# Start-up and second-sequence layernorm pipeline rescheduled (early K/Q groups, wider staging for x and h), and the last window's xr mix moved to another engine

A Trainium2 kernel in raw Bass for eight cores, reviewed for correctness before it was run.

## The reference

~~~python
import numpy as np
import jax
import jax.numpy as jnp
def _softmax(x, axis=-1):
    return jax.nn.softmax(x, axis=axis)
def _gelu(x):
    return jax.nn.gelu(x, approximate=True)
def _silu(x):
    return jax.nn.silu(x)
def _sigmoid(x):
    return jax.nn.sigmoid(x)
def _layernorm(x, axis=-1, eps=1e-5):
    m = jnp.mean(x, axis=axis, keepdims=True)
    v = jnp.var(x, axis=axis, keepdims=True)
    return (x - m) / jnp.sqrt(v + eps)
def _scatter_add(tgt, idx, src, axis=0):
    return tgt.at[idx].add(src)
def _segment_sum(src, seg, n):
    return jax.ops.segment_sum(src, seg, n)
kernel_name = 'mk_seq_preln_d1_jaxref_1024_8910de'
def setup_inputs(seed: int = 0):
    np.random.seed(seed)
    _w = jnp.asarray
    def _L0_attn_setup():
        import math
        import jax, jax.numpy as jnp
        import numpy as np
        N_HEADS = 16
        D_EMBED = 1024
        key = jax.random.key(seed)
        ks = jax.random.split(key, 5)
        b, l, d = (2, 2048, D_EMBED)
        return {'x': jax.random.normal(ks[0], (b, l, d), dtype=jnp.float32), 'w_in': jax.random.normal(ks[1], (3 * d, d), dtype=jnp.float32) * 0.02, 'b_in': jax.random.normal(ks[2], (3 * d,), dtype=jnp.float32) * 0.02, 'w_out': jax.random.normal(ks[3], (d, d), dtype=jnp.float32) * 0.02, 'b_out': jax.random.normal(ks[4], (d,), dtype=jnp.float32) * 0.02}
    _L0_attn_in = _L0_attn_setup()
    def _L0_ffn_setup():
        import jax, jax.numpy as jnp
        import numpy as np
        DIM = 1024
        def _reference_tuple_inner(x, W_r, W_k, W_v, mu_r, mu_k):
            B, T, C = x.shape
            x_prev = jnp.concatenate([jnp.zeros((B, 1, C), x.dtype), x[:, :-1, :]], axis=1)
            xr = mu_r * x + (1.0 - mu_r) * x_prev
            xk = mu_k * x + (1.0 - mu_k) * x_prev
            r = jax.nn.sigmoid(jnp.einsum('btc,dc->btd', xr, W_r))
            k = jnp.einsum('btc,dc->btd', xk, W_k)
            k_act = jnp.square(jax.nn.relu(k))
            out = r * jnp.einsum('btc,dc->btd', k_act, W_v)
            new_state = x[:, -1, :]
            return (out, new_state)
        key = jax.random.key(seed)
        ks = jax.random.split(key, 6)
        B, T, C = (8, 2048, DIM)
        x = jax.random.normal(ks[0], (B, T, C), dtype=jnp.float32)
        s = 1.0 / np.sqrt(C)
        W_r = jax.random.uniform(ks[1], (C, C), jnp.float32, -s, s)
        W_k = jax.random.uniform(ks[2], (C, C), jnp.float32, -s, s)
        W_v = jax.random.uniform(ks[3], (C, C), jnp.float32, -s, s)
        mu_r = jax.random.uniform(ks[4], (C,), jnp.float32)
        mu_k = jax.random.uniform(ks[5], (C,), jnp.float32)
        return {'x': x, 'W_r': W_r, 'W_k': W_k, 'W_v': W_v, 'mu_r': mu_r, 'mu_k': mu_k}
    _L0_ffn_in = _L0_ffn_setup()
    _d = {
        "L0_attn_x": _L0_attn_in["x"],
        "L0_attn_w_in": _L0_attn_in["w_in"],
        "L0_attn_b_in": _L0_attn_in["b_in"],
        "L0_attn_w_out": _L0_attn_in["w_out"],
        "L0_attn_b_out": _L0_attn_in["b_out"],
        "L0_ffn_W_r": _L0_ffn_in["W_r"],
        "L0_ffn_W_k": _L0_ffn_in["W_k"],
        "L0_ffn_W_v": _L0_ffn_in["W_v"],
        "L0_ffn_mu_r": _L0_ffn_in["mu_r"],
        "L0_ffn_mu_k": _L0_ffn_in["mu_k"],
    }
    _x0 = _d["L0_attn_x"]
    _d["L0_attn_x"] = jax.random.normal(jax.random.fold_in(jax.random.key(seed), 1), (16, 2048, 1024), dtype=_x0.dtype)
    del _x0
    return _d
def reference(L0_attn_x, L0_attn_w_in, L0_attn_b_in, L0_attn_w_out, L0_attn_b_out, L0_ffn_W_r, L0_ffn_W_k, L0_ffn_W_v, L0_ffn_mu_r, L0_ffn_mu_k):
    def _L0_attn_ref(x, w_in, b_in, w_out, b_out):
        import math
        import jax, jax.numpy as jnp
        import numpy as np
        N_HEADS = 16
        D_EMBED = 1024
        b, l, d = x.shape
        h = N_HEADS
        scale = 1.0 / math.sqrt(d // h)
        x_proj = (x @ w_in.T + b_in).reshape(b, l, h, -1)
        q, k, v = jnp.split(x_proj, 3, axis=-1)
        att = jnp.einsum('blhd,bmhd->blmh', q, k) * scale
        att = jax.nn.softmax(att, axis=2)
        opt = jnp.einsum('blmh,blhd->blhd', att, v).reshape(b, l, d)
        return opt @ w_out.T + b_out
    def _L0_ffn_ref(x, W_r, W_k, W_v, mu_r, mu_k):
        import jax, jax.numpy as jnp
        import numpy as np
        DIM = 1024
        def _reference_tuple_inner(x, W_r, W_k, W_v, mu_r, mu_k):
            B, T, C = x.shape
            x_prev = jnp.concatenate([jnp.zeros((B, 1, C), x.dtype), x[:, :-1, :]], axis=1)
            xr = mu_r * x + (1.0 - mu_r) * x_prev
            xk = mu_k * x + (1.0 - mu_k) * x_prev
            r = jax.nn.sigmoid(jnp.einsum('btc,dc->btd', xr, W_r))
            k = jnp.einsum('btc,dc->btd', xk, W_k)
            k_act = jnp.square(jax.nn.relu(k))
            out = r * jnp.einsum('btc,dc->btd', k_act, W_v)
            new_state = x[:, -1, :]
            return (out, new_state)
        return _reference_tuple_inner(x, W_r, W_k, W_v, mu_r, mu_k)[0]
    x = L0_attn_x
    x = x + _L0_attn_ref(_layernorm(x, axis=-1), L0_attn_w_in, L0_attn_b_in, L0_attn_w_out, L0_attn_b_out)
    x = x + _L0_ffn_ref(_layernorm(x, axis=-1), L0_ffn_W_r, L0_ffn_W_k, L0_ffn_W_v, L0_ffn_mu_r, L0_ffn_mu_k)
    return x
~~~

## The kernel before

This version passed the check below.

~~~python
import numpy as np
import ml_dtypes
import concourse.bass as bass
import concourse.mybir as mybir
from concourse.bass_utils import run_bass_kernel_spmd
from contextlib import ExitStack
F32 = mybir.dt.float32
BF16 = mybir.dt.bfloat16
AF = mybir.ActivationFunctionType
OP = mybir.AluOpType
NH, DH, C, T = 16, 64, 1024, 2048
NCH = 8
NSEQ = 2
NWIN = 8
BIG = 3.0e38
EPS = 1e-5
RT_HALF = 0.7071067811865476
WIDX = {m: 2 * i for i, m in enumerate(("K", "Q", "V", "O", "F", "R", "G"))}
CAST_ORDER = (4, 5, 6, 7, 0, 8, 9, 10, 12, 11, 13, 2, 3, 1)
N_DIRECT = 4
HX, HR = 2, 3
HEAD = 12
def k_slot(s, c):
    return c if s == 0 else (8 + c if c < 4 else c - 4)
def pair_no(w, d, lt):
    return 32 * w + 4 * d + lt
def window_groups(w):
    at = {i: [] for i in range(64)}
    def put(i, *item):
        at[i].append(item)
    if w == 0:
        for d in range(7):
            for b in range(4):
                put(8 * d + b, "grp", "K", 0, d + 1, b)
            put(8 * d + 4, "grp", "Q", 0, d + 1, 0)
        for d in range(8):
            put(56 + d, "grp", "Q", 1, d, 0)
        for i in range(14):
            put(4 * i + 3, "cast", CAST_ORDER[i])
        for t in range(16):
            put(max(4 * t - 4, 0), "xl", 16 + t)
            put(4 * t + 2, "ln1", 16 + t)
            put(min(4 * t + 4, 63), "norm", "ln1", 16 + t)
    if w > 0:
        post_groups(put, w - 1, 2 if w == 4 else 0)
        if w < 7 and w != 4:
            for d in range(8):
                put(54 + d, "grp", "Q", w + 1, d, 0)
        if w == 1:
            put(0, "hT", HR, 1, 1, w)
            put(8, "hT", 0, 1, 0, w)
            for c in range(4):
                put((8, 9, 18, 19)[c], "grp", "K", 1, c, 1)
                put(20 + c, "grp", "K", 1, c, 0)
            put(26, "hT", 0, 0, 2, w)
        elif w == 2:
            put(0, "hT", HR, 1, 3, w)
            put(8, "hT", 1, 1, 2, w)
            for c in range(4):
                put((8, 9, 18, 19)[c], "grp", "K", 1, c, 3)
                put(20 + c, "grp", "K", 1, c, 2)
            put(26, "hT", 1, 0, 3, w)
        elif w == 3:
            put(8, "hT", 0, 1, 0, w)
        elif w == 4:
            put(0, "hT", HX, 1, 2, w)
            put(0, "hT", HR, 1, 3, w)
            put(8, "hT", 1, 1, 1, w)
            for i, (c, b) in zip((8, 9) + tuple(range(18, 32)),
                                 [(c, b) for b in (2, 3, 0, 1) for c in range(4, 8)]):
                put(i, "grp", "K", 1, c, b)
            for d in range(8):
                put(56 + d, "grp", "Q", 5, d, 0)
        elif w in (5, 6):
            put(8, "hT", (w - 1) % 2, 1, w - 3, w)
    for lt in range(4):
        put(56 + lt, "xload", w, lt)
        put(60 + lt, "xb", w, lt)
    return at
def post_groups(put, w, late):
    put(1, "alpha", w)
    for half in range(2):
        for lt in range(4):
            put(4 * half + lt, "grp", "V", w, half, lt)
    for lt in range(4):
        for half in range(2):
            put(10 + 2 * lt + half, "grp", "O", w, half, lt)
        put(12 + 2 * lt, "ln2", w, lt)
        put(14 + 2 * lt, "norm", "ln2", w, lt)
    turn = {0: 20, 1: 20, 3: 24, 7: 19}.get(w, 15)
    for lt in range(4):
        put(max(turn, 15 + 2 * lt) if w < 7 else 21, "mixk", w, lt)
    for lt in range(4):
        put(max(turn, 22), "mixr", w, lt)
    for c in range(8):
        put(30 + late + c, "grp", "F", w, c, 0)
    for half in range(2):
        for lt in range(4):
            put(38 + late + 8 * half + 2 * lt, "grp", "R", w, half, lt)
            put(39 + late + 8 * half + 2 * lt, "grp", "G", w, half, lt)
def build_order():
    order = [("xl", n) for n in range(HEAD)]
    for n in range(16):
        order.append(("ln1", n))
        if n >= 1:
            order.append(("norm", "ln1", n - 1))
            if n - 1 + HEAD < 16:
                order.append(("xl", n - 1 + HEAD))
        if n >= 2:
            order.append(("turn", n - 2))
    order.append(("norm", "ln1", 15))
    order.append(("turn", 14))
    order.append(("turn", 15))
    pend = []
    def add(item):
        if item[0] == "grp":
            while pend:
                order.append(("ev",) + pend.pop(0))
            order.append(item)
            pend.append(item[1:])
        else:
            order.append(item)
    for g in (("K", 0, 0, 0), ("Q", 0, 0, 0), ("K", 0, 0, 1), ("K", 0, 0, 2), ("K", 0, 0, 3)):
        add(("grp",) + g)
    for w in range(NWIN):
        at = window_groups(w)
        for i in range(64):
            p, mh = 32 * w + i // 2, i % 2
            order.append(("score", p, mh))
            while pend:
                order.append(("ev",) + pend.pop(0))
            order.append(("rowb", p, mh))
            if mh == 0 and p > 0:
                order.append(("exp", 2 * p - 1))
            if mh == 1:
                order.append(("exp", 2 * p))
            for item in at[i]:
                add(item)
    while pend:
        order.append(("ev",) + pend.pop(0))
    order.append(("exp", 511))
    tail = {i: [] for i in range(64)}
    post_groups(lambda i, *item: tail[i].append(item), 7, 0)
    for i in range(64):
        while pend:
            order.append(("ev",) + pend.pop(0))
        for item in tail[i]:
            add(item)
    while pend:
        order.append(("ev",) + pend.pop(0))
    return order
def group_weight(kind, a, b, c):
    if kind in ("K", "Q"):
        return WIDX[kind] + b // 4
    if kind == "F":
        return WIDX[kind] + b // 4
    return WIDX[kind] + b
def group_block(kind, a, b, c):
    if kind == "K":
        return (a, c)
    return (a // 4, a % 4)
def plan():
    order = build_order()
    gno, wslot, loads = {}, {}, []
    slots = [[None, -1], [None, -1], [None, -1]]
    hbuf = {(0, b): [b, 0] for b in range(4)}
    hcount = [0, 0, 0, 0]
    pe_done = [-1, -1, -1, -1]
    hwait, hready = {}, {}
    mixwait = {}
    for item in order:
        if item[0] == "grp":
            g = len(gno)
            gno[item[1:]] = g
            q = group_weight(*item[1:])
            hit = [i for i in range(3) if slots[i][0] == q]
            if hit:
                i = hit[0]
            else:
                i = min(range(3), key=lambda j: slots[j][1])
                loads.append((q, i, slots[i][1]))
                slots[i][0] = q
            slots[i][1] = g
            n_in_slot = sum(1 for ld in loads if ld[1] == i)
            wslot[item[1:]] = (i, n_in_slot)
            if item[1] in ("K", "Q", "V"):
                buf, n = hbuf[group_block(*item[1:])]
                hready[item[1:]] = (buf, n)
                pe_done[buf] = g
            elif item[1] == "F":
                pe_done[HX] = g
            elif item[1] == "R":
                pe_done[HR] = g
        elif item[0] == "hT":
            _, buf, s, b, _w = item
            for key in [k for k, v in hbuf.items() if v[0] == buf]:
                del hbuf[key]
            hcount[buf] += 1
            hbuf[(s, b)] = [buf, hcount[buf]]
            hwait[item] = (pe_done[buf], hcount[buf])
        elif item[0] == "mixk":
            mixwait[item] = (pe_done[HX], pe_done[HR])
            for key in [k for k, v in hbuf.items() if v[0] in (HX, HR)]:
                del hbuf[key]
    out = [("wfirst", 0), ("wfirst", 1)]
    by_group = {}
    for n, (q, i, g) in enumerate(loads):
        if g >= 0:
            by_group.setdefault(g, []).append(n)
    g = -1
    for item in order:
        out.append(item)
        if item == ("ln1", 9):
            out.append(("wload", 0))
        if item == ("ln1", 12):
            out.append(("wload", 1))
        if item == ("score", 2, 0):
            out.append(("wload", 2))
        if item[0] == "grp":
            g += 1
            for n in by_group.get(g, []):
                out.append(("wload", n))
    return out, gno, wslot, loads, hwait, hready, mixwait
def build_program():
    nc = bass.Bass("TRN2", target_bir_lowering=False)
    x_in = nc.dram_tensor("x_in", [NSEQ, T, C], F32, kind="ExternalInput")
    wpk = nc.dram_tensor("wpk", [14, 128, 4096], F32, kind="ExternalInput")
    cols_in = nc.dram_tensor("cols_in", [128, 32], F32, kind="ExternalInput")
    ident_in = nc.dram_tensor("ident_in", [128, 128], BF16, kind="ExternalInput")
    rows_in = nc.dram_tensor("rows_in", [128, 2048], F32, kind="ExternalInput")
    out_tm = nc.dram_tensor("out_tm", [NSEQ, T, C], F32, kind="ExternalOutput")
    hscr = nc.dram_tensor("hscr", [NSEQ, T, C], BF16, kind="Internal")
    wscr = nc.dram_tensor("wscr", [14, 128, 4096], BF16, kind="Internal")
    ctx = ExitStack()
    A = ctx.enter_context
    def sb(name, cols, dt):
        return A(nc.sbuf_tensor(name, [128, cols], dt))
    kb = sb("kb", 12 * 2048, BF16)
    qb = sb("qb", 9 * 512, BF16)
    srow = sb("srow", 3 * 2048, F32)
    wbuf = sb("wbuf", 3 * 4096, BF16)
    hts = [sb("hT0", 4096, BF16), sb("hT1", 4096, BF16), sb("xkT", 4096, BF16), sb("xrT", 4096, BF16)]
    xkT, xrT = hts[HX], hts[HR]
    optT = sb("optT", 4096, BF16)
    h2T = sb("h2T", 8 * 528, BF16)
    xs = [sb("x_ln0", 1024, F32), sb("x_ln1", 1024, F32)] + [sb("x_r%d" % i, 1024, F32) for i in range(4)]
    xr_ = xs[2:]
    head_x = [t[:, :] for t in xr_ + xs[:2]] + [srow[:, i * 1024:(i + 1) * 1024] for i in range(6)]
    hb = sb("hb", 4 * 1024, BF16)
    tmp = sb("tmp", 4 * 512, F32)
    opb = sb("opb", 4 * 512, BF16)
    ident = sb("ident", 128, BF16)
    rows = sb("rows", 2048, F32)
    cols = sb("cols", 32, F32)
    bq8 = sb("bq8", 8, F32)
    zb = sb("zb", 128, F32)
    rz = sb("rz", 64, F32)
    alpha = sb("alpha", 128, F32)
    nm = sb("nm", 8, F32)
    st = sb("st", 4 * 12, F32)
    mv = sb("mv", 4 * 2, F32)
    rs_t = sb("rs_t", 4 * 4, F32)
    half_neg = sb("half_neg", 1, F32)
    sg = [A(nc.psum_tensor("sg%d" % i, [128, 1024], F32)) for i in range(3)]
    pacc = [A(nc.psum_tensor("pacc%d" % i, [128, 512], F32)) for i in range(2)]
    order, gno, wslot, loads, hwait, hready, mixwait = plan()
    def sem(name):
        return A(nc.semaphore(name))
    s_const = sem("cols_loaded")
    s_bias = sem("rows_loaded")
    s_w0 = [sem("w_first%d" % i) for i in range(2)]
    s_turn = sem("tile_turned")
    s_tv = sem("turned_out_dve")
    s_ta = sem("turned_out_act")
    s_m7 = sem("scaled_made_dve")
    s_head = [sem("x_head%d" % i) for i in range(HEAD)]
    s_x = [sem("x_loaded%d" % i) for i in range(6)]
    s_w = [sem("w_loaded%d" % i) for i in range(3)]
    s_wd = [sem("w_cast_in%d" % i) for i in range(3)]
    s_cast = [sem("w_cast%d" % i) for i in range(14)]
    s_hst = [sem("h_stored%d" % i) for i in range(4)]
    s_tr = [sem("h_turned%d" % i) for i in range(4)]
    s_hT = [sem("hT_loaded%d" % i) for i in range(4)]
    s_opt = [sem("opt_turned%d" % i) for i in range(4)]
    s_out = [sem("out_stored%d" % i) for i in range(4)]
    s_grp = sem("grp_done")
    BF = [sem("bank_free0"), sem("bank_free1")]
    s_sc = sem("scores_done")
    s_row = sem("row_half_out")
    s_exp = sem("exp_done")
    s_bn = sem("stats_step")
    s_mv = sem("moments_made")
    s_rstd = sem("rstd_step")
    s_norm = sem("norm_made")
    s_al = sem("alpha_step")
    s_vp = sem("opt_made")
    s_xb = sem("bias_added")
    s_prev = sem("prev_made")
    s_d = sem("diff_made")
    s_m = sem("scaled_made")
    s_xk = sem("xk_made")
    s_xr = sem("xr_made")
    s_ka = sem("ka_made")
    s_fin = sem("sum_made")
    s_ini = sem("init_made")
    block = A(nc.Block())
    def ev(g):
        return BF[g % 2], g // 2 + 1
    norm_no, tr_cnt, st_cnt = {}, {}, {}
    ntr, nst = [0] * 4, [0] * 4
    hb_free, tr_of, st_of = {}, {}, {}
    for item in order:
        if item[0] in ("ln1", "ln2"):
            n = len(norm_no)
            norm_no[item] = n
            hb_free[n] = (ntr[n % 4], nst[n % 4])
            if item[0] == "ln2":
                ntr[n % 4] += 1
                tr_of[n] = ntr[n % 4]
            if item[0] == "ln1" and item[1] >= 8:
                nst[n % 4] += 1
                st_of[n] = nst[n % 4]
    x_cnt, xs_n = {}, [0] * 6
    for item in order:
        if item[0] == "xl":
            if item[1] < 16:
                x_cnt[item] = (item[1] % HEAD, item[1] // HEAD + 1)
            else:
                xs_n[item[1] % 2] += 1
                x_cnt[item] = (item[1] % 2, xs_n[item[1] % 2])
        elif item[0] == "xload":
            xs_n[2 + item[2]] += 1
            x_cnt[item] = (2 + item[2], xs_n[2 + item[2]])
    n_direct = [sum(1 for ld in loads[:N_DIRECT] if ld[1] == i) for i in range(3)]
    def ln1_x(n):
        i, cnt = x_cnt[("xl", n)]
        return (head_x[i], s_head[i], 16 * cnt) if n < 16 else (xs[i][:, :], s_x[i], 16 * cnt)
    def wt(label, m, lo, n):
        o = wslot[label][0] * 4096 + m * 512 + lo
        return wbuf[:, o:o + n]
    def s_rows(r, mh):
        o = (r % 3) * 2048 + mh * 1024
        return srow[:, o:o + 1024]
    def turned(n):
        return sg[n % 3][:, 0:512].bitcast(BF16)
    def tb(i):
        return tmp[:, i * 512:(i + 1) * 512]
    def h2(hf, lt, shift):
        o = 16 + lt * 128 + shift
        return h2T.rearrange("p (m c) -> p m c", m=8)[:, 4 * hf:4 * hf + 4, o:o + 128]
    def tile3(t, hf, lt):
        return t.rearrange("p (m c) -> p m c", m=8)[:, 4 * hf:4 * hf + 4, lt * 128:(lt + 1) * 128]
    def tail_t(hf):
        return srow[:, hf * 512:(hf + 1) * 512].rearrange("p (m c) -> p m c", m=4)
    def tmix(hf):
        return tb(2 + hf).rearrange("p (m c) -> p m c", m=4)
    def mu3(o, hf):
        return cols[:, o + 4 * hf:o + 4 * hf + 4].unsqueeze(2).to_broadcast([128, 4, 128])
    bv = rows[:, 0:1024]
    bo = rows[:, 1024:2048]
    @block.tensor
    def _(e):
        for item in order:
            kind = item[0]
            if kind == "score":
                _, p, mh = item
                w, d, lt = p // 32, (p % 32) // 4, p % 4
                if lt == 0:
                    need = [gno[("K", w // 4, d, 2 * mh)], gno[("K", w // 4, d, 2 * mh + 1)], gno[("Q", w, d, 0)]]
                    for g in need:
                        e.wait_ge(*ev(g))
                n = 2 * p + mh
                if n > 0:
                    e.wait_ge(s_row, 2 * n - 1)
                qo = ((8 * w + d) % 9) * 512 + lt * 128
                ko = k_slot(w // 4, d) * 2048 + mh * 1024
                for h in range(2):
                    for ab in range(2):
                        r0 = ab * 64
                        mm = e.matmul(sg[(2 * n + ab) % 3][:, h * 512:(h + 1) * 512],
                                      qb[r0:r0 + 64, qo:qo + 128],
                                      kb[r0:r0 + 64, ko + h * 512:ko + (h + 1) * 512],
                                      start=True, stop=True, tile_position=(r0, 0))
                        if h == 1:
                            mm.then_inc(s_sc, 1)
            elif kind == "turn":
                n = item[1]
                if n == 0:
                    e.wait_ge(s_const, 32)
                e.wait_ge(s_norm, n + 1)
                if n >= 3:
                    k = n - 3
                    e.wait_ge(s_ta if k % 2 else s_tv, k // 2 + 1)
                for m in range(8):
                    mm = e.transpose(turned(n)[:, m * 128:(m + 1) * 128],
                                     hb[:, (n % 4) * 1024 + m * 128:(n % 4) * 1024 + (m + 1) * 128], ident[:, :])
                mm.then_inc(s_turn, 1)
            elif kind == "grp":
                label = item[1:]
                what, a, b, c = label
                g = gno[label]
                i, n = wslot[label]
                if g < 5:
                    e.wait_ge(s_w0[i], 16)
                elif n <= n_direct[i]:
                    e.wait_ge(s_wd[i], 16 * n)
                else:
                    e.wait_ge(s_w[i], 16 * (n - n_direct[i]))
                if what in ("K", "Q", "V"):
                    buf, nh = hready[label]
                    if nh == 0:
                        e.wait_ge(s_tv, 2 * buf + 2)
                        e.wait_ge(s_ta, 2 * buf + 2)
                    else:
                        e.wait_ge(s_hT[buf], 16 * nh)
                    src = hts[buf]
                elif what == "O":
                    e.wait_ge(s_opt[c], 32 * (a + 1))
                elif what == "F":
                    e.wait_ge(s_xk, 8 * (a + 1))
                elif what == "R":
                    e.wait_ge(s_xr, 8 * (a + 1))
                elif what == "G":
                    e.wait_ge(s_ka, 8 * (a + 1))
                if g >= 2:
                    e.wait_ge(*ev(g - 2))
                po = pacc[g % 2][:, :]
                for m in range(8):
                    if what in ("K", "Q"):
                        lhs, rhs = wt(label, m, (b % 4) * 128, 128), src[:, m * 512:(m + 1) * 512]
                    elif what == "F":
                        lhs, rhs = wt(label, m, (b % 4) * 128, 128), xkT[:, m * 512:(m + 1) * 512]
                    else:
                        t = {"V": hts[hready[label][0]] if what == "V" else None, "O": optT, "R": xrT, "G": optT}[what]
                        lhs, rhs = t[:, m * 512 + c * 128:m * 512 + (c + 1) * 128], wt(label, m, 0, 512)
                    mm = e.matmul(po, lhs, rhs, start=(m == 0), stop=(m == 7))
                mm.then_inc(s_grp, 1)
    @block.vector
    def _(e):
        for item in order:
            kind = item[0]
            if kind in ("score", "rowb"):
                _, p, mh = item
                n = 2 * p + mh
                for ab in ((0,) if kind == "score" else (1,)):
                    r = 2 * p + ab
                    e.wait_ge(s_sc, 2 * n + ab + 1)
                    col = nm[:, (r % 4) * 2 + mh:(r % 4) * 2 + mh + 1]
                    src = sg[(2 * n + ab) % 3][:, :]
                    if mh == 0:
                        if r >= 3:
                            e.wait_ge(s_exp, r - 2)
                        e.tensor_scalar(s_rows(r, 0), src, 1.0, BIG, op0=OP.mult, op1=OP.min,
                                        accum_out=col).then_inc(s_row, 1)
                    else:
                        e.wait_ge(s_row, 4 * p + ab + 1)
                        e.tensor_scalar(s_rows(r, 1), src, 1.0, nm[:, (r % 4) * 2:(r % 4) * 2 + 1],
                                        op0=OP.mult, op1=OP.min, accum_out=col).then_inc(s_row, 1)
            elif kind in ("ln1", "ln2"):
                n = norm_no[item]
                j = n % 4
                if kind == "ln1":
                    src, sem_x, cnt = ln1_x(item[1])
                    e.wait_ge(sem_x, cnt)
                else:
                    _, w, lt = item
                    e.wait_ge(*ev(gno[("O", w, 0, lt)]))
                    e.wait_ge(*ev(gno[("O", w, 1, lt)]))
                    src = xr_[lt]
                if n >= 4:
                    e.wait_ge(s_norm, n - 3)
                e.bn_stats(st[:, j * 12:j * 12 + 6], src[:, 0:512]).then_inc(s_bn, 1)
                e.bn_stats(st[:, j * 12 + 6:j * 12 + 12], src[:, 512:1024]).then_inc(s_bn, 1)
                e.wait_ge(s_bn, 2 * n + 2)
                e.bn_aggr(mv[:, 2 * j:2 * j + 2], st[:, j * 12:(j + 1) * 12]).then_inc(s_mv, 1)
            elif kind == "turn" and item[1] % 2 == 0:
                n = item[1]
                e.wait_ge(s_turn, n + 1)
                e.tensor_copy(hts[n // 4].rearrange("p (m c) -> p m c", m=8)[:, :, (n % 4) * 128:(n % 4 + 1) * 128],
                              turned(n).rearrange("p (m c) -> p m c", m=8)).then_inc(s_tv, 1)
            elif kind == "mixk" and item[1] == 7:
                _, w, lt = item
                e.wait_ge(s_prev, w + 1)
                e.wait_ge(s_xr, 8 * w)
                e.wait_ge(s_grp, max(mixwait[item]) + 1)
                e.wait_ge(s_tr[lt], 16 * tr_of[norm_no[("ln2", w, lt)]])
                for hf in range(2):
                    e.tensor_tensor(tile3(xrT, hf, lt), h2(hf, lt, 0), h2(hf, lt, -1), op=OP.subtract).then_inc(s_d, 1)
                for hf in range(2):
                    e.wait_ge(s_d, 8 * w + 2 * lt + hf + 1)
                    if lt > 0:
                        e.wait_ge(s_xk, 8 * w + 2 * lt + hf - 1)
                    e.tensor_tensor(tail_t(hf), tile3(xrT, hf, lt), mu3(16, hf), op=OP.mult).then_inc(s_m7, 1)
                for hf in range(2):
                    e.wait_ge(s_m7, 2 * lt + hf + 1)
                    e.tensor_tensor(tile3(xkT, hf, lt), tail_t(hf), h2(hf, lt, -1), op=OP.add).then_inc(s_xk, 1)
            elif kind == "alpha":
                w = item[1]
                e.wait_ge(s_exp, 64 * (w + 1))
                if w >= 2:
                    e.wait_ge(s_vp, 8 * (w - 1))
                z = zb[:, (w % 2) * 64:(w % 2) * 64 + 64]
                e.reciprocal(rz[:, :], z).then_inc(s_al, 1)
                e.wait_ge(s_al, 2 * w + 1)
                e.tensor_tensor(alpha[:, (w % 2) * 64:(w % 2) * 64 + 64], z, rz[:, :],
                                op=OP.mult).then_inc(s_al, 1)
            elif kind == "ev":
                label = item[1:]
                what, a, b, c = label
                g = gno[label]
                if what == "V":
                    k = 4 * b + c
                    if k >= 4:
                        e.wait_ge(s_vp, 8 * a + k - 3)
                    elif a > 0:
                        e.wait_ge(s_fin, 8 * a)
                    e.wait_ge(s_grp, g + 1)
                    if a == 0 and k == 0:
                        e.wait_ge(s_bias, 16)
                    e.tensor_tensor(tb(k % 4), pacc[g % 2][:, :], bv[:, b * 512:(b + 1) * 512],
                                    op=OP.add).then_inc(BF[g % 2], 1)
                elif what == "O":
                    e.wait_ge(s_xb, 4 * a + c + 1)
                    e.wait_ge(s_grp, g + 1)
                    xh = xr_[c][:, b * 512:(b + 1) * 512]
                    e.tensor_tensor(xh, pacc[g % 2][:, :], xh, op=OP.add).then_inc(BF[g % 2], 1)
                elif what == "G":
                    k = 4 * b + c
                    e.wait_ge(*ev(gno[("R", a, b, c)]))
                    e.wait_ge(s_grp, g + 1)
                    e.scalar_tensor_tensor(tb(k % 4), tb(k % 4), 1.0, pacc[g % 2][:, :],
                                           op0=OP.add, op1=OP.mult).then_inc(BF[g % 2], 1)
    @block.scalar
    def _(e):
        e.wait_ge(s_const, 32)
        e.wait_ge(s_ini, 2)
        for item in order:
            kind = item[0]
            if kind == "exp":
                r = item[1]
                p, ab = r // 2, r % 2
                w, d, lt = p // 32, (p % 32) // 4, p % 4
                e.wait_ge(s_row, 4 * p + 3 + ab)
                zc = (w % 2) * 64 + lt * 16 + 2 * d + ab
                o = (r % 3) * 2048
                e.activation(srow[:, o:o + 2048], srow[:, o:o + 2048], AF.Exp,
                             bias=nm[:, (r % 4) * 2 + 1:(r % 4) * 2 + 2], scale=-1.0,
                             accum_out=zb[:, zc:zc + 1]).then_inc(s_exp, 1)
            elif kind == "turn" and item[1] % 2 == 1:
                n = item[1]
                e.wait_ge(s_turn, n + 1)
                e.activation(hts[n // 4].rearrange("p (m c) -> p m c", m=8)[:, :, (n % 4) * 128:(n % 4 + 1) * 128],
                             turned(n).rearrange("p (m c) -> p m c", m=8), AF.Copy).then_inc(s_ta, 1)
            elif kind == "norm":
                n = norm_no[item[1:]]
                j = n % 4
                src = ln1_x(item[2])[0] if item[1] == "ln1" else xr_[item[3]]
                if 4 <= n < 20:
                    e.wait_ge(s_turn, n - 3)
                if hb_free[n][0]:
                    e.wait_ge(s_tr[j], 16 * hb_free[n][0])
                if hb_free[n][1]:
                    e.wait_ge(s_hst[j], 16 * hb_free[n][1])
                e.wait_ge(s_rstd, 3 * n + 3)
                e.activation(hb[:, j * 1024:(j + 1) * 1024], src[:, :], AF.Identity,
                             bias=rs_t[:, 4 * j + 2:4 * j + 3], scale=rs_t[:, 4 * j + 1:4 * j + 2]).then_inc(s_norm, 1)
            elif kind == "ev":
                label = item[1:]
                what, a, b, c = label
                g = gno[label]
                if what == "K":
                    if a == 1 and b >= 4:
                        e.wait_ge(s_sc, 4 * pair_no(3, b - 4, 3) + 4)
                    e.wait_ge(s_grp, g + 1)
                    o = k_slot(a, b) * 2048 + c * 512
                    e.activation(kb[:, o:o + 512], pacc[g % 2][:, :], AF.Identity,
                                 bias=cols[:, b:b + 1]).then_inc(BF[g % 2], 1)
                elif what == "Q":
                    n = 8 * a + b
                    if n >= 9:
                        e.wait_ge(s_sc, 4 * pair_no((n - 9) // 8, (n - 9) % 8, 3) + 4)
                    e.wait_ge(s_grp, g + 1)
                    e.activation(qb[:, (n % 9) * 512:(n % 9 + 1) * 512], pacc[g % 2][:, :], AF.Identity,
                                 bias=bq8[:, b:b + 1], scale=-0.125).then_inc(BF[g % 2], 1)
                elif what == "F":
                    if b < 2:
                        e.wait_ge(s_vp, 8 * (a + 1))
                    else:
                        e.wait_ge(s_ka, 8 * a + b - 1)
                    e.wait_ge(s_grp, g + 1)
                    e.activation(tb(b % 2), pacc[g % 2][:, :], AF.Relu, scale=RT_HALF).then_inc(BF[g % 2], 1)
                elif what == "R":
                    k = 4 * b + c
                    if k >= 4:
                        e.wait_ge(s_fin, 8 * a + k - 3)
                    elif k >= 2:
                        e.wait_ge(s_xr, 8 * (a + 1))
                    else:
                        e.wait_ge(s_ka, 8 * (a + 1))
                    e.wait_ge(s_grp, g + 1)
                    e.activation(tb(k % 4), pacc[g % 2][:, :], AF.Tanh, scale=0.5).then_inc(BF[g % 2], 1)
    @block.gpsimd
    def _(e):
        e.memset(half_neg[:, :], -0.5).then_inc(s_ini, 1)
        e.memset(bass.AP(h2T, 15, [[8 * 528, 128], [528, 8]]), 0.0).then_inc(s_prev, 1)
        e.wait_ge(s_const, 32)
        e.tensor_scalar(bq8[:, :], cols[:, 8:16], -0.125, None, op0=OP.mult).then_inc(s_ini, 1)
        for item in order:
            kind = item[0]
            if kind == "wfirst":
                q, i, g = loads[item[1]]
                e.dma_start(wbuf[:, i * 4096:(i + 1) * 4096].rearrange("p (m c) -> p m c", m=8)[:, :, 0:128],
                            wpk[q, :, :].rearrange("p (m c) -> p m c", m=8)[:, :, 0:128]).then_inc(s_w0[i], 16)
            elif kind == "wload" and item[1] < 2:
                q, i, g = loads[item[1]]
                e.dma_start(wbuf[:, i * 4096:(i + 1) * 4096].rearrange("p (m c) -> p m c", m=8)[:, :, 128:512],
                            wpk[q, :, :].rearrange("p (m c) -> p m c", m=8)[:, :, 128:512]).then_inc(s_wd[i], 16)
            elif kind == "wload" and item[1] < N_DIRECT:
                q, i, g = loads[item[1]]
                if g >= 0:
                    e.wait_ge(s_grp, g + 1)
                e.dma_start(wbuf[:, i * 4096:(i + 1) * 4096], wpk[q, :, :]).then_inc(s_wd[i], 16)
            elif kind == "cast":
                q = item[1]
                e.dma_start(wscr[q, :, :], wpk[q, :, :]).then_inc(s_cast[q], 16)
            elif kind in ("ln1", "ln2"):
                n = norm_no[item]
                j = n % 4
                if n == 0:
                    e.wait_ge(s_ini, 2)
                if n >= 4:
                    e.wait_ge(s_norm, n - 3)
                e.wait_ge(s_mv, n + 1)
                e.tensor_scalar(rs_t[:, 4 * j:4 * j + 1], mv[:, 2 * j + 1:2 * j + 2], float(EPS), None,
                                op0=OP.add).then_inc(s_rstd, 1)
                e.wait_ge(s_rstd, 3 * n + 1)
                e.tensor_tensor(rs_t[:, 4 * j + 1:4 * j + 2], rs_t[:, 4 * j:4 * j + 1], half_neg[:, :],
                                op=OP.pow).then_inc(s_rstd, 1)
                e.wait_ge(s_rstd, 3 * n + 2)
                e.tensor_scalar(rs_t[:, 4 * j + 2:4 * j + 3], mv[:, 2 * j:2 * j + 1], rs_t[:, 4 * j + 1:4 * j + 2], -1.0,
                                op0=OP.mult, op1=OP.mult).then_inc(s_rstd, 1)
            elif kind == "xb":
                _, w, lt = item
                i, cnt = x_cnt[("xload", w, lt)]
                e.wait_ge(s_x[i], 16 * cnt)
                e.wait_ge(s_bias, 16)
                e.tensor_tensor(xr_[lt][:, :], xr_[lt][:, :], bo, op=OP.add).then_inc(s_xb, 1)
            elif kind == "mixk" and item[1] < 7:
                _, w, lt = item
                if lt == 0:
                    e.wait_ge(s_vp, 8 * (w + 1))
                    e.wait_ge(s_prev, w + 1)
                    if w > 0:
                        e.wait_ge(s_xr, 8 * w)
                if max(mixwait[item]) >= 0:
                    e.wait_ge(s_grp, max(mixwait[item]) + 1)
                e.wait_ge(s_tr[lt], 16 * tr_of[norm_no[("ln2", w, lt)]])
                for hf in range(2):
                    e.tensor_tensor(tile3(xrT, hf, lt), h2(hf, lt, 0), h2(hf, lt, -1), op=OP.subtract).then_inc(s_d, 1)
                for hf in range(2):
                    k = 8 * w + 2 * lt + hf
                    e.wait_ge(s_d, k + 1)
                    if lt > 0:
                        e.wait_ge(s_xk, k - 1)
                    e.tensor_tensor(tmix(hf), tile3(xrT, hf, lt), mu3(16, hf), op=OP.mult).then_inc(s_m, 1)
                for hf in range(2):
                    k = 8 * w + 2 * lt + hf
                    e.wait_ge(s_m, 16 * w + 2 * lt + hf + 1)
                    e.tensor_tensor(tile3(xkT, hf, lt), tmix(hf), h2(hf, lt, -1), op=OP.add).then_inc(s_xk, 1)
            elif kind == "mixr":
                _, w, lt = item
                for hf in range(2):
                    k = 8 * w + 2 * lt + hf
                    if lt > 0:
                        e.wait_ge(s_xr, k - 1)
                    elif w < 7:
                        e.wait_ge(s_xk, 8 * w + 7 + hf)
                    if w == 7:
                        e.wait_ge(s_xk, k + 1)
                    e.tensor_tensor(tmix(hf), tile3(xrT, hf, lt), mu3(24, hf), op=OP.mult).then_inc(s_m, 1)
                for hf in range(2):
                    e.wait_ge(s_m, 16 * w + (8 if w < 7 else 0) + 2 * lt + hf + 1)
                    e.tensor_tensor(tile3(xrT, hf, lt), tmix(hf), h2(hf, lt, -1), op=OP.add).then_inc(s_xr, 1)
                if lt == 3:
                    e.wait_ge(s_xr, 8 * (w + 1))
                    first = bass.AP(h2T, 15, [[8 * 528, 128], [528, 8]])
                    if w % 4 == 3:
                        e.memset(first, 0.0).then_inc(s_prev, 1)
                    else:
                        e.tensor_copy(first, bass.AP(h2T, 527, [[8 * 528, 128], [528, 8]])).then_inc(s_prev, 1)
            elif kind == "ev":
                label = item[1:]
                what, a, b, c = label
                g = gno[label]
                if what == "V":
                    k = 4 * b + c
                    if k == 0:
                        e.wait_ge(s_al, 2 * a + 2)
                    e.wait_ge(*ev(g))
                    n = 8 * a + k
                    if n >= 4:
                        pn = n - 4
                        e.wait_ge(s_opt[pn % 4], 16 * (2 * (pn // 8) + (pn % 8) // 4 + 1))
                    al = alpha[:, (a % 2) * 64 + c * 16 + 8 * b:(a % 2) * 64 + c * 16 + 8 * b + 8]
                    t3 = tb(k % 4).rearrange("p (h d) -> p h d", h=8)
                    o3 = opb[:, (n % 4) * 512:(n % 4 + 1) * 512].rearrange("p (h d) -> p h d", h=8)
                    e.tensor_tensor(o3, t3, al.unsqueeze(2).to_broadcast([128, 8, 64]),
                                    op=OP.mult).then_inc(s_vp, 1)
                elif what == "F":
                    e.wait_ge(*ev(g))
                    if b == 0:
                        e.wait_ge(s_grp, gno[("O", a, 1, 3)] + 1)
                    e.tensor_tensor(optT[:, b * 512:(b + 1) * 512], tb(b % 2), tb(b % 2),
                                    op=OP.mult).then_inc(s_ka, 1)
                elif what == "G":
                    k = 4 * b + c
                    e.wait_ge(*ev(g))
                    xh = xr_[c][:, b * 512:(b + 1) * 512]
                    e.tensor_tensor(xh, tb(k % 4), xh, op=OP.add).then_inc(s_fin, 1)
    @block.sync
    def _(e):
        e.dma_start(cols[:, :], cols_in[:, :]).then_inc(s_const, 16)
        e.dma_start(ident[:, :], ident_in[:, :]).then_inc(s_const, 16)
        for item in order:
            kind = item[0]
            if kind == "xl":
                n = item[1]
                i, cnt = x_cnt[item]
                if HEAD <= n < 16:
                    e.wait_ge(s_norm, n - HEAD + 1)
                elif n in (16, 17):
                    e.wait_ge(s_norm, 6)
                elif n > 17:
                    e.wait_ge(s_norm, n - 1)
                s, t = n // 16, n % 16
                dst, sem_x, cnt = ln1_x(n)
                e.dma_start(dst, x_in[s, t * 128:(t + 1) * 128, :]).then_inc(sem_x, 16)
                if n == 20:
                    e.dma_start(rows[:, :], rows_in[:, :]).then_inc(s_bias, 16)
            elif kind == "wload" and item[1] >= N_DIRECT:
                q, i, g = loads[item[1]]
                e.wait_ge(s_cast[q], 16)
                e.wait_ge(s_grp, g + 1)
                e.dma_start(wbuf[:, i * 4096:(i + 1) * 4096], wscr[q, :, :]).then_inc(s_w[i], 16)
            elif kind == "norm" and item[1] == "ln1":
                n = item[2]
                s, t = n // 16, n % 16
                j = norm_no[item[1:]] % 4
                e.wait_ge(s_norm, norm_no[item[1:]] + 1)
                if n >= 8:
                    e.dma_start(hscr[s, t * 128:(t + 1) * 128, :], hb[:, j * 1024:(j + 1) * 1024]
                                ).then_inc(s_hst[j], 16)
            elif kind == "hT":
                _, buf, s, b, _w = item
                g, cnt = hwait[item]
                for j in range(4):
                    e.wait_ge(s_hst[j], 16 * st_of[norm_no[("ln1", 16 * s + 4 * b + j)]])
                e.wait_ge(s_grp, g + 1)
                e.dma_start_transpose(hts[buf].rearrange("p (m c) -> p m c", m=8)[:, :, :],
                                      hscr[s, b * 512:(b + 1) * 512, :]).then_inc(s_hT[buf], 16)
            elif kind == "norm":
                _, _l, w, lt = item
                n = norm_no[item[1:]]
                j = n % 4
                e.wait_ge(s_norm, n + 1)
                e.wait_ge(s_prev, w + 1)
                o = h2T.rearrange("p (m c) -> p m c", m=8)[:, :, 16 + lt * 128:16 + (lt + 1) * 128]
                e.dma_start_transpose(o, hb[:, j * 1024:(j + 1) * 1024]).then_inc(s_tr[j], 16)
            elif kind == "xload":
                _, w, lt = item
                i, cnt = x_cnt[item]
                if w > 0:
                    e.wait_ge(s_out[lt], 32 * w)
                else:
                    e.wait_ge(s_norm, 16)
                t0 = (w % 4) * 512 + lt * 128
                e.dma_start(xr_[lt][:, :], x_in[w // 4, t0:t0 + 128, :]).then_inc(s_x[i], 16)
            elif kind == "ev":
                label = item[1:]
                what, a, b, c = label
                if what == "V":
                    n = 8 * a + 4 * b + c
                    e.wait_ge(s_vp, n + 1)
                    if a > 0:
                        e.wait_ge(s_grp, gno[("G", a - 1, 1, 3)] + 1)
                    o = optT.rearrange("p (m c) -> p m c", m=8)[:, 4 * b:4 * b + 4, c * 128:(c + 1) * 128]
                    e.dma_start_transpose(o, opb[:, (n % 4) * 512:(n % 4 + 1) * 512]).then_inc(s_opt[c], 16)
                elif what == "G":
                    e.wait_ge(s_fin, 8 * a + 4 * b + c + 1)
                    t0 = (a % 4) * 512 + c * 128
                    e.dma_start(out_tm[a // 4, t0:t0 + 128, b * 512:(b + 1) * 512],
                                xr_[c][:, b * 512:(b + 1) * 512]).then_inc(s_out[c], 16)
        for c in range(4):
            e.wait_ge(s_out[c], 32 * NWIN)
    ctx.close()
    return nc
def _halves(MT):
    return [MT[:, h * 512:(h + 1) * 512].reshape(8, 128, 512).transpose(1, 0, 2).reshape(128, 4096)
            for h in range(2)]
def _host_prep(inputs):
    w_in = np.asarray(inputs["L0_attn_w_in"], np.float32)
    b_in = np.asarray(inputs["L0_attn_b_in"], np.float32)
    perm = [[h * 192 + o + i for h in range(NH) for i in range(64)] for o in (0, 64, 128)]
    mats = [w_in[perm[1]], w_in[perm[0]], w_in[perm[2]],
            np.asarray(inputs["L0_attn_w_out"], np.float32),
            np.asarray(inputs["L0_ffn_W_k"], np.float32),
            np.asarray(inputs["L0_ffn_W_r"], np.float32),
            np.asarray(inputs["L0_ffn_W_v"], np.float32)]
    wpk = np.empty((14, 128, 4096), np.float32)
    for i, m in enumerate(mats):
        wpk[2 * i], wpk[2 * i + 1] = _halves(m.T)
    cols = np.empty((128, 32), np.float32)
    for i, v in enumerate((b_in[perm[1]], b_in[perm[0]],
                           np.asarray(inputs["L0_ffn_mu_k"], np.float32),
                           np.asarray(inputs["L0_ffn_mu_r"], np.float32))):
        cols[:, 8 * i:8 * i + 8] = v.reshape(8, 128).T
    rows = np.empty((128, 2048), np.float32)
    rows[:, 0:1024] = b_in[perm[2]][None, :]
    rows[:, 1024:2048] = np.asarray(inputs["L0_attn_b_out"], np.float32)[None, :]
    return dict(wpk=wpk, cols_in=cols, rows_in=rows, ident_in=np.eye(128, dtype=ml_dtypes.bfloat16))
def kernel(**inputs):
    x = np.asarray(inputs["L0_attn_x"], np.float32)
    shared = _host_prep(inputs)
    nc = build_program()
    in_maps = []
    for core in range(8):
        m = dict(shared)
        m["x_in"] = np.ascontiguousarray(x[core * NSEQ:(core + 1) * NSEQ])
        in_maps.append(m)
    res = run_bass_kernel_spmd(nc, in_maps, core_ids=list(range(8)))
    return np.concatenate([r["out_tm"] for r in res.results], axis=0).astype(np.float32)
if __name__ == "__main__":
    nc = build_program()
    print("built OK")
~~~

## The change

The first K and Q projection groups are issued inside the start-up transpose loop, as soon as each 512-token block has been turned, instead of after all sixteen tiles. Normalised tiles 8 to 15 are staged in the part of `kb` that the second sequence's keys fill only later, so their start-up norms no longer wait for `hb` slots. The second sequence's x tiles rotate over six buffers, `x_ln0`, `x_ln1` and the four residual tiles, and are normalised every third half-step of window 0. In the tail, `mixr` of window 7 runs on the Vector engine with scratch in `srow`, to take it off GpSimd.

~~~diff
--- before.py
+++ after.py
@@ -36,12 +36,15 @@
         for d in range(8):
             put(56 + d, "grp", "Q", 1, d, 0)
         for i in range(14):
             put(4 * i + 3, "cast", CAST_ORDER[i])
+        for t in range(6):
+            put(0, "xl", 16 + t)
         for t in range(16):
-            put(max(4 * t - 4, 0), "xl", 16 + t)
-            put(4 * t + 2, "ln1", 16 + t)
-            put(min(4 * t + 4, 63), "norm", "ln1", 16 + t)
+            put(3 * t + 2, "ln1", 16 + t)
+            put(3 * t + 4, "norm", "ln1", 16 + t)
+            if t + 6 < 16:
+                put(3 * t + 4, "xl", 22 + t)
     if w > 0:
         post_groups(put, w - 1, 2 if w == 4 else 0)
         if w < 7 and w != 4:
             for d in range(8):
@@ -99,19 +102,8 @@
             put(38 + late + 8 * half + 2 * lt, "grp", "R", w, half, lt)
             put(39 + late + 8 * half + 2 * lt, "grp", "G", w, half, lt)
 def build_order():
     order = [("xl", n) for n in range(HEAD)]
-    for n in range(16):
-        order.append(("ln1", n))
-        if n >= 1:
-            order.append(("norm", "ln1", n - 1))
-            if n - 1 + HEAD < 16:
-                order.append(("xl", n - 1 + HEAD))
-        if n >= 2:
-            order.append(("turn", n - 2))
-    order.append(("norm", "ln1", 15))
-    order.append(("turn", 14))
-    order.append(("turn", 15))
     pend = []
     def add(item):
         if item[0] == "grp":
             while pend:
@@ -119,10 +111,21 @@
             order.append(item)
             pend.append(item[1:])
         else:
             order.append(item)
-    for g in (("K", 0, 0, 0), ("Q", 0, 0, 0), ("K", 0, 0, 1), ("K", 0, 0, 2), ("K", 0, 0, 3)):
-        add(("grp",) + g)
+    for n in range(18):
+        if n < 16:
+            order.append(("ln1", n))
+        if 1 <= n < 17:
+            order.append(("norm", "ln1", n - 1))
+            if n - 1 + HEAD < 16:
+                order.append(("xl", n - 1 + HEAD))
+        if n >= 2:
+            order.append(("turn", n - 2))
+            if (n - 2) % 4 == 3:
+                add(("grp", "K", 0, 0, (n - 2) // 4))
+            if n - 2 == 7:
+                add(("grp", "Q", 0, 0, 0))
     for w in range(NWIN):
         at = window_groups(w)
         for i in range(64):
             p, mh = 32 * w + i // 2, i % 2
@@ -325,10 +328,11 @@
         if item[0] == "xl":
             if item[1] < 16:
                 x_cnt[item] = (item[1] % HEAD, item[1] // HEAD + 1)
             else:
-                xs_n[item[1] % 2] += 1
-                x_cnt[item] = (item[1] % 2, xs_n[item[1] % 2])
+                i = (item[1] - 16) % 6
+                xs_n[i] += 1
+                x_cnt[item] = (i, xs_n[i])
         elif item[0] == "xload":
             xs_n[2 + item[2]] += 1
             x_cnt[item] = (2 + item[2], xs_n[2 + item[2]])
     n_direct = [sum(1 for ld in loads[:N_DIRECT] if ld[1] == i) for i in range(3)]
@@ -342,8 +346,12 @@
         o = (r % 3) * 2048 + mh * 1024
         return srow[:, o:o + 1024]
     def turned(n):
         return sg[n % 3][:, 0:512].bitcast(BF16)
+    def hb_tile(n):
+        if 8 <= n < 16:
+            return kb[:, 16384 + (n - 8) * 1024:16384 + (n - 7) * 1024]
+        return hb[:, (n % 4) * 1024:(n % 4 + 1) * 1024]
     def tb(i):
         return tmp[:, i * 512:(i + 1) * 512]
     def h2(hf, lt, shift):
         o = 16 + lt * 128 + shift
@@ -392,9 +400,9 @@
                     k = n - 3
                     e.wait_ge(s_ta if k % 2 else s_tv, k // 2 + 1)
                 for m in range(8):
                     mm = e.transpose(turned(n)[:, m * 128:(m + 1) * 128],
-                                     hb[:, (n % 4) * 1024 + m * 128:(n % 4) * 1024 + (m + 1) * 128], ident[:, :])
+                                     hb_tile(n)[:, m * 128:(m + 1) * 128], ident[:, :])
                 mm.then_inc(s_turn, 1)
             elif kind == "grp":
                 label = item[1:]
                 what, a, b, c = label
@@ -477,8 +485,19 @@
                 n = item[1]
                 e.wait_ge(s_turn, n + 1)
                 e.tensor_copy(hts[n // 4].rearrange("p (m c) -> p m c", m=8)[:, :, (n % 4) * 128:(n % 4 + 1) * 128],
                               turned(n).rearrange("p (m c) -> p m c", m=8)).then_inc(s_tv, 1)
+            elif kind == "mixr" and item[1] == 7:
+                _, w, lt = item
+                for hf in range(2):
+                    if lt > 0:
+                        e.wait_ge(s_xr, 8 * w + 2 * lt + hf - 1)
+                    else:
+                        e.wait_ge(s_xk, 8 * w + 7 + hf)
+                    e.tensor_tensor(tail_t(hf), tile3(xrT, hf, lt), mu3(24, hf), op=OP.mult).then_inc(s_m7, 1)
+                for hf in range(2):
+                    e.wait_ge(s_m7, 8 + 2 * lt + hf + 1)
+                    e.tensor_tensor(tile3(xrT, hf, lt), tail_t(hf), h2(hf, lt, -1), op=OP.add).then_inc(s_xr, 1)
             elif kind == "mixk" and item[1] == 7:
                 _, w, lt = item
                 e.wait_ge(s_prev, w + 1)
                 e.wait_ge(s_xr, 8 * w)
@@ -554,22 +573,27 @@
             elif kind == "norm":
                 n = norm_no[item[1:]]
                 j = n % 4
                 src = ln1_x(item[2])[0] if item[1] == "ln1" else xr_[item[3]]
-                if 4 <= n < 20:
+                if 4 <= n < 8:
                     e.wait_ge(s_turn, n - 3)
-                if hb_free[n][0]:
+                elif 16 <= n < 20:
+                    e.wait_ge(s_turn, n - 11)
+                if n >= 20 and hb_free[n][0]:
                     e.wait_ge(s_tr[j], 16 * hb_free[n][0])
-                if hb_free[n][1]:
+                if n >= 20 and hb_free[n][1]:
                     e.wait_ge(s_hst[j], 16 * hb_free[n][1])
                 e.wait_ge(s_rstd, 3 * n + 3)
-                e.activation(hb[:, j * 1024:(j + 1) * 1024], src[:, :], AF.Identity,
+                e.activation(hb_tile(n), src[:, :], AF.Identity,
                              bias=rs_t[:, 4 * j + 2:4 * j + 3], scale=rs_t[:, 4 * j + 1:4 * j + 2]).then_inc(s_norm, 1)
             elif kind == "ev":
                 label = item[1:]
                 what, a, b, c = label
                 g = gno[label]
                 if what == "K":
+                    if a == 1 and b < 4:
+                        for j in range(4):
+                            e.wait_ge(s_hst[j], 32)
                     if a == 1 and b >= 4:
                         e.wait_ge(s_sc, 4 * pair_no(3, b - 4, 3) + 4)
                     e.wait_ge(s_grp, g + 1)
                     o = k_slot(a, b) * 2048 + c * 512
@@ -666,21 +690,19 @@
                 for hf in range(2):
                     k = 8 * w + 2 * lt + hf
                     e.wait_ge(s_m, 16 * w + 2 * lt + hf + 1)
                     e.tensor_tensor(tile3(xkT, hf, lt), tmix(hf), h2(hf, lt, -1), op=OP.add).then_inc(s_xk, 1)
-            elif kind == "mixr":
+            elif kind == "mixr" and item[1] < 7:
                 _, w, lt = item
                 for hf in range(2):
                     k = 8 * w + 2 * lt + hf
                     if lt > 0:
                         e.wait_ge(s_xr, k - 1)
-                    elif w < 7:
+                    else:
                         e.wait_ge(s_xk, 8 * w + 7 + hf)
-                    if w == 7:
-                        e.wait_ge(s_xk, k + 1)
                     e.tensor_tensor(tmix(hf), tile3(xrT, hf, lt), mu3(24, hf), op=OP.mult).then_inc(s_m, 1)
                 for hf in range(2):
-                    e.wait_ge(s_m, 16 * w + (8 if w < 7 else 0) + 2 * lt + hf + 1)
+                    e.wait_ge(s_m, 16 * w + 8 + 2 * lt + hf + 1)
                     e.tensor_tensor(tile3(xrT, hf, lt), tmix(hf), h2(hf, lt, -1), op=OP.add).then_inc(s_xr, 1)
                 if lt == 3:
                     e.wait_ge(s_xr, 8 * (w + 1))
                     first = bass.AP(h2T, 15, [[8 * 528, 128], [528, 8]])
@@ -729,14 +751,16 @@
                 if HEAD <= n < 16:
                     e.wait_ge(s_norm, n - HEAD + 1)
                 elif n in (16, 17):
                     e.wait_ge(s_norm, 6)
-                elif n > 17:
-                    e.wait_ge(s_norm, n - 1)
+                elif n < 22:
+                    e.wait_ge(s_norm, 16)
+                else:
+                    e.wait_ge(s_norm, n - 5)
                 s, t = n // 16, n % 16
                 dst, sem_x, cnt = ln1_x(n)
                 e.dma_start(dst, x_in[s, t * 128:(t + 1) * 128, :]).then_inc(sem_x, 16)
-                if n == 20:
+                if n == 27:
                     e.dma_start(rows[:, :], rows_in[:, :]).then_inc(s_bias, 16)
             elif kind == "wload" and item[1] >= N_DIRECT:
                 q, i, g = loads[item[1]]
                 e.wait_ge(s_cast[q], 16)
@@ -747,9 +771,9 @@
                 s, t = n // 16, n % 16
                 j = norm_no[item[1:]] % 4
                 e.wait_ge(s_norm, norm_no[item[1:]] + 1)
                 if n >= 8:
-                    e.dma_start(hscr[s, t * 128:(t + 1) * 128, :], hb[:, j * 1024:(j + 1) * 1024]
+                    e.dma_start(hscr[s, t * 128:(t + 1) * 128, :], hb_tile(norm_no[item[1:]])
                                 ).then_inc(s_hst[j], 16)
             elif kind == "hT":
                 _, buf, s, b, _w = item
                 g, cnt = hwait[item]
@@ -764,16 +788,16 @@
                 j = n % 4
                 e.wait_ge(s_norm, n + 1)
                 e.wait_ge(s_prev, w + 1)
                 o = h2T.rearrange("p (m c) -> p m c", m=8)[:, :, 16 + lt * 128:16 + (lt + 1) * 128]
-                e.dma_start_transpose(o, hb[:, j * 1024:(j + 1) * 1024]).then_inc(s_tr[j], 16)
+                e.dma_start_transpose(o, hb_tile(n)).then_inc(s_tr[j], 16)
             elif kind == "xload":
                 _, w, lt = item
                 i, cnt = x_cnt[item]
                 if w > 0:
                     e.wait_ge(s_out[lt], 32 * w)
                 else:
-                    e.wait_ge(s_norm, 16)
+                    e.wait_ge(s_norm, 32)
                 t0 = (w % 4) * 512 + lt * 128
                 e.dma_start(xr_[lt][:, :], x_in[w // 4, t0:t0 + 128, :]).then_inc(s_x[i], 16)
             elif kind == "ev":
                 label = item[1:]
~~~

## The check

The check is the build for the chip, then a run in the instruction-level simulator with its race detector on. The run must end, and the outputs must be finite and agree with the reference within bounds. The ways it can end:

A. it passes
B. a data race: two accesses to the same memory (SBUF, PSUM or DRAM) that nothing orders, a PSUM bank conflict among them
C. a semaphore race: a wait that different increments can meet, or an increment or clear that is not ordered with a wait and can change what the wait sees
D. deadlock or hang: instructions wait on each other for ever, whether the build finds the cycle, the simulator stops, or the run times out
E. NaN or inf turns up in an output or on the way
F. wrong values: finite, but they differ from the reference by more than the check allows
G. a read of memory that was never written or still holds another tile's data, or an access out of bounds
H. the build refuses the kernel: no space, an operand or instruction that the hardware rules do not allow, or a check of the builder such as low-precision accumulation
I. the chip stops the program with an error

## The review, before the run

**`kb` as staging for h (highest risk).** `hb_tile(n)` for n = 8..15 covers columns 16384..24575. These are slots 8..11 of 12, the last ending exactly at 12*2048.
- Sequence 0 uses slots 0..7. The next writer is the ACT eviction of K with a=1, b<4, in windows 1 and 2.
- The PE reads are closed: ACT's own odd turn 15 waited `s_turn` for 16.
- The store reads are closed: norms 20..23 on ACT wait `s_hst[j]` for 48, and the new wait for 32 follows.

**`s_hst` counts (least trusted place).** Stores 8+j, 12+j and 16+j now share `s_hst[j]` with no wait between them, where the old code kept one in flight.
- A wait for 16 or 32 while all three were open could be met by the wrong pair.
- The first waiter is norm 20+j, at 16*3 = 48. It needs all three, and store 20+j is issued only after that norm.
- The later small waits come behind it. ACT has already seen 80 through norms 28..31. Sync waits for 64 at the first `hT` of window 1, before the `hT` that asks for 16.
- So each small wait follows an ordered larger one. Only a detector that ignores this order would object.

**`hb` reuse.** Norms 4..7 wait for turns 0..3. Norms 16..19 reuse slots last read by turns 4..7, and `s_turn, n - 11` gives 5..8. Tiles 4..7 are never stored. From n = 20 the old counts apply; n = 32 waits for 96, the six stores of its slot.

**x buffers.**
- Tiles 16 and 17 replace head tiles 4 and 5 (`s_norm` 6).
- Tiles 18..21 replace 12..15 (`s_norm` 16).
- Tile n≥22 replaces n-6 and waits for n-5, which is the norm of n-6.
- Norm follows `bn_stats` through `s_mv` and `s_rstd`, so the Vector reads are covered.
- Counts per `s_x` slot are 3,3,3,3,2,2. The window-0 `xload` then gets 4,4,3,3 from `x_cnt`, which `xb` uses. Its new wait `s_norm` 32 covers tiles 26, 27, 30 and 31 in the residual buffers.

**Early groups.** The new order is K0, K1, Q, K2, K3, so g = 0..4.
- `g < 5` still names the groups that need only the first 128 weight columns. `loads[0]` is still K and `loads[1]` still Q.
- Group K b waits `s_tv` and `s_ta` for 2b+2, the evictions of tiles 4b..4b+3, which are all placed earlier.
- K0's eviction comes before Q's group on ACT, so Q's wait on `BF[0]` ≥ 1 is met.
- Score 0 overwrites `sg[0]` and `sg[1]`. PE has already waited for 8 and 8 in K3, so turns 13..15 are out.
- The same chain includes norm 15, so `srow` no longer holds live x tiles when row 0 is written.

**Deadlock.** Every engine walks the same list, and each new wait points to an earlier entry. `norm` 16+t stands before `xl` 22+t at half-step 3t+4. The last norm is at 49 and `xload` starts at 56. `rows` at tile 27 still loads before `xb` and V need it.

**`mixr` of window 7 on Vector.**
- All four `mixk` precede it in order.
- For lt=0 it waits `s_xk` 63 and 64, which frees each `tail_t` half. For lt>0 it waits `s_xr` 56+2lt+hf-1, the previous add of that half.
- `s_m7` runs 1..8 in `mixk` and 9..16 here, matching `8 + 2 * lt + hf + 1`.
- `s_xr` ends at 64, as R requires, and Vector has already waited for GpSimd's 56.
- `srow` is free because `alpha` of window 7 waited `s_exp` 512.
- The dropped final `s_prev` increment has no waiter; the maximum waited is 8, from the initial one plus windows 0..6.
- R's write of `tb(2)` and `tb(3)` used to rely on GpSimd's `s_xr`. ACT has itself waited `s_vp` 64 in F, so V's readers are done.

**Numerics and layout.** The dtypes are the same (bf16 staging, fp32 scratch), and so is the arithmetic.

A 88%, B 3%, C 4%, D 2%, E 0.5%, F 1%, G 0.5%, H 0.5%, I 0.5%.

Forecast: A

## The result

The version deadlocked.

~~~text
DeadlockException: Deadlock detected!
simulate(): machine quiescent with 5 timeline(s) still parked — deadlock:
  core 0 I-12345: parked on SemWait { wait: SyncWait { sync_type: semaphore, id: 174, ant_name: Some("rstd_step"), wait_mode: sem_ge_imm, wait_value: Some(3), wait_reg: None }, receive_overhead_ns: 4 }
  core 0 I-14377: parked on SemWait { wait: SyncWait { sync_type: semaphore, id: 173, ant_name: Some("moments_made"), wait_mode: sem_ge_imm, wait_value: Some(1), wait_reg: None }, receive_overhead_ns: 8 }
  core 0 I-16036: parked on SemWait { wait: SyncWait { sync_type: semaphore, id: 175, ant_name: Some("norm_made"), wait_mode: sem_ge_imm, wait_value: Some(16), wait_reg: None }, receive_overhead_ns: 0 }
  core 0 I-47: parked on SemWait { wait: SyncWait { sync_type: semaphore, id: 175, ant_name: Some("norm_made"), wait_mode: sem_ge_imm, wait_value: Some(1), wait_reg: None }, receive_overhead_ns: 12 }
  core 0 I-8139: parked on SemWait { wait: SyncWait { sync_type: semaphore, id: 108, ant_name: Some("x_head0"), wait_mode: sem_ge_imm, wait_value: Some(16), wait_reg: None }, receive_overhead_ns: 11 }
  Core 0: ACT waits for PL, PL waits for DVE, DVE waits for SP, SP waits for ACT.
  Core 0: ACT is stuck at I-12345 (EventSemaphore, just before kernel.py:586): rstd_step (Sem174) is 0 and must be >= 3. PL I-14378 (TensorScalarPtr, kernel.py:658) would add 1, but comes 1 instruction after I-14377, where PL is stuck; 191 more instructions would add to it.
  Core 0: PL is stuck at I-14377 (EventSemaphore, just before kernel.py:658): moments_made (Sem173) is 0 and must be >= 1. DVE I-8143 (BNStatsAggregate, kernel.py:483) would add 1, but comes 4 instructions after I-8139, where DVE is stuck; 63 more instructions would add to it.
  Core 0: DVE is stuck at I-8139 (EventSemaphore, just before kernel.py:480): x_head0 (Sem108) is 0 and must be >= 16. SP I-16037 (DMACopy, kernel.py:761) would add 16, but comes 1 instruction after I-16036, where SP is stuck; 1 more instruction would add to it.
  Core 0: SP is stuck at I-16036 (EventSemaphore, just before kernel.py:761): norm_made (Sem175) is 0 and must be >= 16. ACT I-12346 (Activation, kernel.py:586) would add 1, but comes 1 instruction after I-12345, where ACT is stuck; 63 more instructions would add to it.
  Core 0: PE is stuck at I-47 (EventSemaphore, just before kernel.py:403): norm_made (Sem175) is 0 and must be >= 1. ACT I-12346 (Activation, kernel.py:586) would add 1, but comes 1 instruction after I-12345, where ACT is stuck; 63 more instructions would add to it.
~~~

## The repair

A later version passed the same check. Against the failing version:

~~~diff
--- before.py
+++ after.py
@@ -752,9 +752,9 @@
                     e.wait_ge(s_norm, n - HEAD + 1)
                 elif n in (16, 17):
                     e.wait_ge(s_norm, 6)
-                elif n < 22:
+                elif 18 <= n < 22:
                     e.wait_ge(s_norm, 16)
-                else:
+                elif n >= 22:
                     e.wait_ge(s_norm, n - 5)
                 s, t = n // 16, n % 16
                 dst, sem_x, cnt = ln1_x(n)
~~~

## Why

The fault is in the `xl` branch of the Sync block, in the chain that chooses the wait before each x load:

- `if HEAD <= n < 16:` takes tiles 12 to 15, since `HEAD = 12`.
- `elif n in (16, 17):` takes tiles 16 and 17.
- `elif n < 22:` was meant for tiles 18 to 21, but it has no lower bound.
- `else:` takes tiles 22 and above.

Tiles 0 to 11 fail the first two tests and meet the third, so each of them now runs `e.wait_ge(s_norm, 16)`. Before the change the third test was `elif n > 17:`. Tiles 0 to 11 matched no branch and their loads were issued with no wait.

Take n = 0. `build_order` starts with `order = [("xl", n) for n in range(HEAD)]`, so `("xl", 0)` is the first `xl` entry that Sync handles. Before it Sync issues only the `cols` and `ident` loads.

The holder stands far behind the waiter in the same list. `s_norm` is raised by one per `norm` entry on ACT. The sixteenth is `("norm", "ln1", 15)`, added at n = 16 of the start-up loop, after all twelve `xl` entries. Sync therefore waits for a later entry that needs the very load held back:

- SP waits for `norm_made` ≥ 16, just before the DMACopy at kernel.py:761. That copy would raise `x_head0`.
- DVE waits for `x_head0` ≥ 16 in `ln1` 0, ahead of its `bn_stats`.
- PL waits for `moments_made` ≥ 1, which DVE's `bn_aggr` of that tile would give.
- ACT waits for `rstd_step` ≥ 3, which is `3 * n + 3` at n = 0.
- ACT's first `norm` would give `norm_made` its first count, and 16 are needed.

The tool prints the same ring: "ACT waits for PL, PL waits for DVE, DVE waits for SP, SP waits for ACT." PE is parked as well, on `norm_made` ≥ 1 in `turn` 0, but nothing in the ring waits for it. The counts agree: "1 more instruction" for `x_head0` is the load of tile 12, which shares that buffer.

The repair changes two conditions. `elif 18 <= n < 22:` takes tiles 0 to 11 out of the branch that waits for 16, and this breaks the ring. `elif n >= 22:` keeps those tiles from falling into the bare `else`.

With only the first line changed, tile n would wait for `n - 5`: zero or less for tiles 0 to 5, and 1 to 6 for tiles 6 to 11. By count those waits can be met, so this ring would not form. It would still put needless waits on the head loads, and what a wait for a negative value does is not shown (not run).

With only the second line changed, tiles 0 to 11 would still match `n < 22` and the ring would remain (not run).

The two lines cure the fault. The head buffers hold no earlier data when tiles 0 to 11 are loaded, so no wait is needed there, and the passing version before the change had none. The waits for tiles 12 and above keep their values.

The rest of the change plays no part: `hb_tile`, the six-buffer rotation, the early K and Q groups, the `s_hst` waits and window 7's `mixr` on Vector. The repaired version keeps all of it and passes the same check.

## On a chip

It would also hang a chip: the first x load sits behind a semaphore value that only its own dependants can produce. By the Trainium skill's "Debugging Trainium Hangs", an unsatisfiable set of semaphore waits is one cause of a kernel hang, and its "DMA: Bandwidth & Descriptors" says that a DMA's wait is held on the issuing sequencer before dispatch, so the copy would never be sent. No chip run is shown.

## The review in hindsight

The review gave D 2% and forecast A. The step that went wrong is "Every engine walks the same list, and each new wait points to an earlier entry."

It had checked the new waits only for the tiles they were meant for: "Tiles 18..21 replace 12..15 (`s_norm` 16)" and "Tile n≥22 replaces n-6 and waits for n-5". It assumed that the branches select exactly those tiles, and did not run the `if` chain for tiles 0 to 11.

The diff shows the gap. The removed line `elif n > 17:` had a lower bound, and the added `elif n < 22:` has none. Putting n = 0 through the chain gives `e.wait_ge(s_norm, 16)` in front of the first load. `build_order` begins its list with the twelve `xl` entries and places `("norm", "ln1", 15)` much later, so this wait points forward in the list.

The place it trusted least, the shared `s_hst[j]` counts, was not the fault. The repaired version keeps those waits and passes.

## What to carry to other kernels

When a guarded wait in an `if`/`elif` chain is rewritten, run every value of the loop variable through the new chain, above all those that used to match no branch. A test turned from a lower bound into an upper bound, or a final `elif` turned into `else`, can give a wait to trips that had none. Then take each changed wait, beginning with the first one of each engine, and check that the value it waits for is produced by work that does not itself depend on that wait.
